# A change to a kernel

A Trainium2 kernel in raw Bass for eight cores. Each change is traced through the code before it is run; then its result is given, and at the end why.

## The inputs

From the reference program:

~~~python
kernel_name = 'mk_seq_preln_d1_jaxref_1024_73b811'
def setup_inputs(seed: int = 0):
    np.random.seed(seed)
    _w = jnp.asarray
    def _L0_attn_setup():
        import jax, jax.numpy as jnp
        import numpy as np
        B, S, D = (2, 2048, 1024)
        H, DH = (16, 64)
        WINDOW = 128
        key = jax.random.key(seed)
        k1, k2, k3 = jax.random.split(key, 3)
        x = jax.random.normal(k1, (B, S, D), dtype=jnp.float32)
        w_qkv = jax.random.normal(k2, (D, 3 * D), dtype=jnp.float32) * (1.0 / np.sqrt(D))
        w_out = jax.random.normal(k3, (D, D), dtype=jnp.float32) * (1.0 / np.sqrt(D))
        return {'x': x, 'w_qkv': w_qkv, 'w_out': w_out}
    _L0_attn_in = _L0_attn_setup()
    def _L0_ffn_setup():
        import jax, jax.numpy as jnp
        import numpy as np
        QB = 127.0
        EPS = 1e-05
        def _ste(x, q):
            return x + jax.lax.stop_gradient(q - x)
        def bitlinear(x, W, b):
            w_scale = jnp.clip(jnp.mean(jnp.abs(W)), EPS, None)
            Wq = _ste(W, jnp.clip(jnp.round(W / w_scale), -1.0, 1.0) * w_scale)
            x_scale = jnp.clip(jnp.max(jnp.abs(x), axis=-1, keepdims=True), EPS, None)
            xq = _ste(x, jnp.clip(jnp.round(x * (QB / x_scale)), -QB - 1.0, QB) * (x_scale / QB))
            return jnp.einsum('bnd,hd->bnh', xq, Wq) + b
        key = jax.random.key(seed)
        k0, k1, k2 = jax.random.split(key, 3)
        B, N, D = (8, 4096, 1024)
        H = int(D * 4.0)
        x = jax.random.normal(k0, (B, N, D), dtype=jnp.float32)
        W1 = jax.random.normal(k1, (H, D), dtype=jnp.float32) * 0.02
        b1 = jnp.zeros((H,), dtype=jnp.float32)
        W2 = jax.random.normal(k2, (D, H), dtype=jnp.float32) * 0.02
        b2 = jnp.zeros((D,), dtype=jnp.float32)
        return {'x': x, 'W1': W1, 'b1': b1, 'W2': W2, 'b2': b2}
    _L0_ffn_in = _L0_ffn_setup()
    _d = {
        "L0_attn_x": _L0_attn_in["x"],
        "L0_attn_w_qkv": _L0_attn_in["w_qkv"],
        "L0_attn_w_out": _L0_attn_in["w_out"],
        "L0_ffn_W1": _L0_ffn_in["W1"],
        "L0_ffn_b1": _L0_ffn_in["b1"],
        "L0_ffn_W2": _L0_ffn_in["W2"],
        "L0_ffn_b2": _L0_ffn_in["b2"],
    }
    _x0 = _d["L0_attn_x"]
    _d["L0_attn_x"] = jax.random.normal(jax.random.fold_in(jax.random.key(seed), 1), (16, 2048, 1024), dtype=_x0.dtype)
    del _x0
    return _d
~~~

## The kernel

This version passes the check below. Parts that the changes do not touch are left out, as marked.

~~~python
import numpy as np
import ml_dtypes
from contextlib import ExitStack
import concourse.bass as bass
import concourse.mybir as mybir
from concourse.bass_utils import run_bass_kernel_spmd
F32 = mybir.dt.float32
BF16 = mybir.dt.bfloat16
F16 = mybir.dt.float16
F8 = mybir.dt.float8e4
AF = mybir.ActivationFunctionType
ALU = mybir.AluOpType
AX = mybir.AxisListType
B, S, D = 16, 2048, 1024
NCORES = 8
SEQ_PC = B // NCORES
T = 128
TPS = S // T
DC = D // 128
HN, DH = 16, 64
HF = 4096
NEG = -1.0e9
RND = 1536.0
RNW = 192.0
BIG = 3.0e38
_SB_BASE = 16640
_SB_TOP = 229376
class Counts:
    def __init__(self):
        self.now = {}
        self.value = {}
        self.handle = {}
    def mark(self, kind, *key, n=1, ring=None):
        name = kind if ring is None else "%s_%d" % (kind, ring)
        self.now[name] = self.now.get(name, 0) + n
        self.value[(kind,) + key] = (name, self.now[name])
        return self.handle.get(name), n
    def at(self, kind, *key):
        name, v = self.value.get((kind,) + key, (None, 0))
        return self.handle.get(name), v
class Lane:
    def __init__(self, eng):
        self.e = eng
        self.met = {}
    def wait_ge(self, sem, value):
        if sem is not None and value > self.met.get(sem.name, 0):
            self.e.wait_ge(sem, value)
            self.met[sem.name] = value
    def hold(self, ins, sem, value):
        if sem is not None and value > self.met.get(sem.name, 0):
            ins._wait_ge(sem, value)
            self.met[sem.name] = value
        return ins
class Blank:
    def then_inc(self, sem, n):
        return self
    def op(self, *a, **k):
        return self
# ... lines 59 to 62 left out
def _plan(nt):
# ... lines 64 to 66 left out
    for i in range(28):
        tasks.append(("q1", i))
        tasks.append(("a2", i + 4))
    tasks += [("q1", i) for i in range(28, 32)]
    tasks += [("q2", i) for i in range(32)]
# ... lines 72 to 74 left out
    for j in range(7, nstep):
# ... lines 76 to 80 left out
        for _ in range(k):
            if n < ntask:
                at_step[j].append(n)
                n += 1
    assert n == ntask
    assert max(j for j in range(nstep) if at_step[j]) <= nstep - 10
    return tasks, at_step
def _build(nt):
    ntok = nt * T
# ... lines 90 to 93 left out
    x_d = nc.dram_tensor("xc", [ntok, D], F32, kind="ExternalInput").ap()
    wqkv_d = nc.dram_tensor("wqkv", [D, 3 * D], F32, kind="ExternalInput").ap()
    wout_d = nc.dram_tensor("wout", [D, D], F32, kind="ExternalInput").ap()
    w1_d = nc.dram_tensor("w1t", [D, HF], F32, kind="ExternalInput").ap()
    w2_d = nc.dram_tensor("w2t", [HF, D], F32, kind="ExternalInput").ap()
    b1_d = nc.dram_tensor("b1", [HF], F32, kind="ExternalInput").ap()
    b2_d = nc.dram_tensor("b2", [D], F32, kind="ExternalInput").ap()
    identb_d = nc.dram_tensor("identb", [128, 128], BF16, kind="ExternalInput").ap()
    masks_d = nc.dram_tensor("masks", [128, 384], F32, kind="ExternalInput").ap()
    y_d = nc.dram_tensor("y", [ntok, D], F32, kind="ExternalOutput").ap()
    x1_d = nc.dram_tensor("x1sp", [ntok, D], F32, kind="Internal").ap()
    cur = [_SB_BASE]
    def sb(name, n, dt, at=None):
        o = cur[0] if at is None else at
        o = (o + 31) & ~31
        h = nc._state.alloc_sbuf_tensor_at(name, [128, n], dt, offset=o)
        if at is None:
            cur[0] = o + n * mybir.dt.size(dt)
        return h.ap()
    identb = sb("identb", 128, BF16)
    masks = sb("masks", 384, F32)
# ... lines 115 to 141 left out
    kT = sb("kT", 3 * D, BF16)
    vh = [sb("vh%d" % i, D, BF16) for i in range(3)]
    msc_at = (cur[0] + 31) & ~31
    msc = [sb("msc%d" % i, D, F32) for i in range(2)]
    probs = [sb("probs%d" % i, D, BF16) for i in range(2)]
    PT_at = (cur[0] + 31) & ~31
    PT = [sb("PT%d" % i, D, BF16) for i in range(2)]
# ... lines 149 to 177 left out
    HT = [sb("HT%d" % i, 2 * D, BF16, at=qT_at + i * 4096) for i in range(4)]
    SX = [sb("SX%d" % i, 2 * D, BF16, at=msc_at + i * 4096) for i in range(3)]
# ... lines 180 to 183 left out
    def xo(t):
        return x1f[t % 2] if t >= nt - 2 else x1o[t % 2]
    tasks, at_step = _plan(nt)
    ntask = len(tasks)
    number = {k: n for n, k in enumerate(tasks)}
    step_of = {n: j for j in range(nstep) for n in at_step[j]}
    sum_step = {step_of[31] + 1: 0, step_of[91] + 1: 1}
    def slot(n):
        return n % 6 if n < 96 else n % 2
    before_in_slot = {}
    newest = {}
    for n in range(ntask):
        before_in_slot[n] = newest.get(slot(n))
        newest[slot(n)] = n
    rounded = [n for n in range(ntask) if tasks[n][0][0] == "q"]
    before_in_tern = {n: rounded[i - 2] for i, n in enumerate(rounded) if i >= 2}
    def task_src(n):
        kind, i = tasks[n]
        if kind in ("a1", "q1"):
            return w1_d[(i // 4) * 128:(i // 4 + 1) * 128,
                        (i % 4) * D:(i % 4 + 1) * D]
        return w2_d[i * 128:(i + 1) * 128, :]
    def is_q(n):
        return tasks[n][0][0] == "q"
    def pt_on_act(j):
        t, c = j // 4, j % 4
        return (c == 2 and any(is_q(n) for n in at_step[j])) or (t == lt and c < 2)
    bank_users = [("xlnT", 0), ("xlnT", 1), ("PT", 0)]
    for j in range(1, nstep):
        if j == 2:
            bank_users.append(("xlnT", 2))
        bank_users.append(("PT", j))
        if j - 1 in sum_step:
            bank_users.append(("ws0", sum_step[j - 1]))
    bank_users.append(("attnT", lt))
    tbank = {k: i % 2 for i, k in enumerate(bank_users)}
    tfreed = {k: bank_users[i - 2] for i, k in enumerate(bank_users) if i >= 2}
    pieces = []
    for g in range(3):
        for c in range(DC):
            pieces.append((wqkv_d[c * 128:(c + 1) * 128, g * D:(g + 1) * D],
                           wqkv[:, c * 3 * D + g * D:c * 3 * D + (g + 1) * D]))
    for c in range(DC):
        pieces.append((wout_d[c * 128:(c + 1) * 128, :],
                       wout[:, c * D:(c + 1) * D]))
    npc = len(pieces)
    def caster(i):
        if i >= 24 or (i >= 16 and i % 2):
            return "castG"
        return "castA" if i % 2 else "castV"
    def ubank(t, u):
        return (2, 3, 2, 3, 2, 3, 0, 1)[u] if t == 0 else u % 4
    MS = ("M4", "M3", "M1", "M2", "M5", "M6", "M7")
    INTO = {"M4": ((1, 0, 1), (0, 0, 1)), "M3": ((0, 1, 1), (1, 1, 1)),
# ... lines 238 to 240 left out
    NOUT = {}
# ... lines 242 to 244 left out
    USES = [("M3", "S1", "S6", "S5"), ("M5",), ("M2",),
            ("M4", "S1", "S7", "S2")]
    cnt = Counts()
    mark, at = cnt.mark, cnt.at
    with ExitStack() as ctx:
        def ps(name, n, dt):
            return ctx.enter_context(nc.psum_tensor(name, [128, n], dt)).ap()
# ... lines 252 to 258 left out
        def pe_program(pe):
            ffree = [None, None]
            ufree = [None] * 4
            def wait_key(key):
                if key is not None:
                    pe.wait_ge(*at(*key))
            def hold_key(m, key):
                if key is not None:
                    pe.hold(m, *at(*key))
            def x_pe(t):
                b = tbank["xlnT", t]
                pe.wait_ge(*at("const", "id"))
                for c in range(DC):
                    m = pe.e.transpose(out=tb[b][:, c * 128:(c + 1) * 128],
                                       in_=xln[:, c * 128:(c + 1) * 128],
                                       identity=identb)
                    if c == 0:
                        pe.hold(m, *at("xln", t))
                m.then_inc(*mark("X", t))
# ... lines 278 to 294 left out
            def v_pe_first(t):
                wait_key(ffree[0])
                wait_key(ffree[1])
                for c in range(DC):
                    pe.wait_ge(*at(caster(16 + c), 16 + c))
                    for half in range(2):
# ... lines 301 to 304 left out
                        if c == DC - 1:
                            m.then_inc(*mark("V", t, half))
                ffree[0] = ("vh", t, 0)
                ffree[1] = ("vh", t, 1)
            def v_pe(t, half):
                for c in range(DC):
                    o = c * 3 * D + 2 * D + half * 512
                    m = pe.e.matmul(out=fb[half],
                                    lhsT=xlnT[t % 2][:, c * 128:(c + 1) * 128],
                                    rhs=wqkv[:, o:o + 512],
                                    start=c == 0, stop=c == DC - 1)
                    if c == 0:
                        hold_key(m, ffree[half])
                m.then_inc(*mark("V", t, half))
                ffree[half] = ("vh", t, half)
            def keys_of(t, pr, lo):
                if t % TPS == 0:
                    return kT4[lo:lo + 64, t % 3, pr, :]
                s = t % 3
                if s == 0:
                    return kT4[lo:lo + 64, 0:3:2, pr, :]
                return kT4[lo:lo + 64, s - 1:s + 1, pr, :]
            def s_pe(j):
                t, c = j // 4, j % 4
                n = 128 if t % TPS == 0 else 256
                if j == 0:
                    pe.wait_ge(*at("kT", t, 0))
# ... lines 332 to 341 left out
                m.then_inc(*mark("S", j))
            def t_pe(j):
                nb = 1 if (j // 4) % TPS == 0 else 2
                b = tbank["PT", j]
                for hh in range(4):
                    for k in range(nb):
                        i = hh * 2 + k
                        m = pe.e.transpose(out=tb[b][:, i * 128:(i + 1) * 128],
                                           in_=probs[j % 2][:, i * 128:(i + 1) * 128],
                                           identity=identb)
                        if i == 0:
                            pe.hold(m, *at("EXP", j))
                m.then_inc(*mark("T", j))
            def av_pe(j):
                t, c = j // 4, j % 4
                if t % TPS == 0:
                    blocks = [t]
                elif t % 3 == 0:
                    blocks = [t, t - 1]
                else:
                    blocks = [t - 1, t]
                for hh in range(4):
                    h = 4 * c + hh
                    for k, bt in enumerate(blocks):
                        i = hh * 2 + k
                        m = pe.e.matmul(out=av[:, h * 64:(h + 1) * 64],
                                        lhsT=PT[j % 2][:, i * 128:(i + 1) * 128],
                                        rhs=vh[bt % 3][:, h * 64:(h + 1) * 64],
                                        start=k == 0, stop=k == len(blocks) - 1)
                        if hh == 0 and k == 0:
                            pe.hold(m, *at("PT", j))
                m.then_inc(*mark("AV", j))
            def o_pe(t, half, dst, free):
                pe.wait_ge(*at("attnT", t))
                if t == 0:
                    pe.wait_ge(*at("castG", 31))
                for c in range(DC):
                    o = c * D + half * 512
                    m = pe.e.matmul(out=dst, lhsT=attnT[:, c * 128:(c + 1) * 128],
                                    rhs=wout[:, o:o + 512],
                                    start=c == 0, stop=c == DC - 1)
                    if c == 0:
                        hold_key(m, free)
                m.then_inc(*mark("O", t, half))
            def at_pe(t):
                b = tbank["attnT", t]
                for c in range(DC):
                    m = pe.e.transpose(out=tb[b][:, c * 128:(c + 1) * 128],
                                       in_=attn[:, c * 128:(c + 1) * 128],
                                       identity=identb)
                    if c == 0:
                        pe.hold(m, *at("N", t, 1))
                m.then_inc(*mark("AT", t))
            def scale_pe(g):
                b = tbank["ws0", g]
                pe.wait_ge(*at("wsum", g))
                pe.e.matmul(out=tbf[b][:, 0:1], lhsT=ones,
                            rhs=wsc[:, 10 + g:11 + g], start=True,
                            stop=True).then_inc(*mark("WS", g))
            def w1_pe(t, u):
                b = ubank(t, u)
                pe.wait_ge(*at("xqT", t))
                for c in range(DC):
                    o = c * HF + u * 512
                    m = pe.e.matmul(out=ub[b], lhsT=xqT[t % 2][:, c * 128:(c + 1) * 128],
                                    rhs=W1q[:, o:o + 512],
                                    start=c == 0, stop=c == DC - 1)
                    if c == 0:
                        hold_key(m, ufree[b])
                m.then_inc(*mark("W1", t, u))
                ufree[b] = ("hb", t, u)
            def fill(t, c, h):
                if t == 0:
                    if c == 0:
                        v_pe(1, h)
                elif c == 2:
                    o_pe(t - 1, h, fb[h], ffree[h])
                    ffree[h] = ("R", t - 1, h)
                elif t < lt:
                    if c < 2:
                        qk_pe(t + 1, c, h)
                    else:
                        v_pe(t + 1, h)
                else:
                    u = {0: 0, 1: 2, 3: 4}[c] + h
                    ufree[2 + h] = ffree[h]
                    w1_pe(0, u)
                    ffree[h] = ufree[2 + h]
# ... lines 430 to 433 left out
                qk_pe(t, g, 1)
                if (t, g) == (0, 1):
                    s_pe(0)
            s_pe(1)
            t_pe(0)
            v_pe_first(0)
            for j in range(nstep):
                t, c = j // 4, j % 4
                if j and j + 1 < nstep:
                    s_pe(j + 1)
                if j == 2:
                    x_pe(2)
                fill(t, c, 0)
                if j >= 1:
                    av_pe(j - 1)
                    t_pe(j)
                fill(t, c, 1)
                if j - 1 in sum_step:
                    scale_pe(sum_step[j - 1])
            av_pe(nstep - 1)
            ufree[0] = ufree[1] = ("ttr", nstep - 1, 3)
            w1_pe(0, 6)
            w1_pe(0, 7)
            at_pe(lt)
            for h in range(2):
                o_pe(lt, h, av[:, h * 512:(h + 1) * 512], ("N", lt, 1))
            bfree = [("R", lt, 0), ("R", lt, 1), None, None]
            for k in bank_users:
                bfree[2 + tbank[k]] = k
            def hq_in(p, *quarters):
                for q in quarters:
                    for i in range(2):
                        pe.wait_ge(*at("hqT", 2 * p + q // 2, 2 * (q % 2) + i))
# ... lines 467 to 515 left out
        def dve_program(dv):
            def cast(i):
                dv.hold(dv.e.tensor_copy(out=pieces[i][1], in_=wst[i % 16]),
                        *at("wst", i)).then_inc(*mark("castV", i))
            def ln1_stats(t):
                c, x = lnc[t % 2], xr[t % 5]
                dv.hold(dv.e.bn_stats(out=c[:, 0:6], in_=x[:, 0:512]), *at("x", t))
                dv.e.bn_stats(out=c[:, 6:12], in_=x[:, 512:1024]).then_inc(
                    *mark("bn", t))
                dv.hold(dv.e.bn_aggr(out=c[:, 12:14], in_=c[:, 0:12]),
                        *at("bn", t)).then_inc(*mark("mv", t))
            def ttr(j):
                t, c = j // 4, j % 4
                n = 128 if t % TPS == 0 else 256
                if t % TPS == 0:
                    m = masks[:, 128:256]
                elif t % 3 == 0:
                    m = masks[:, 128:384]
                else:
                    m = masks[:, 0:256]
                dv.wait_ge(*at("const", "mask"))
                for pp in range(2):
                    for o in range(2):
                        hh = pp * 2 + o
                        col = 4 * c + hh
                        dv.hold(dv.e.tensor_tensor_reduce(
                            out=msc[j % 2][:, hh * 256:hh * 256 + n],
                            in0=sc[o][:, pp * 256:pp * 256 + n], in1=m,
                            scale=-0.125, scalar=BIG, op0=ALU.add, op1=ALU.min,
                            accum_out=cells[t % 2][:, col:col + 1]),
                            *at("S", j)).then_inc(*mark("ttr", j, hh))
            def pt_ev(j):
                b = tbank["PT", j]
                if (j // 4) % TPS == 0:
                    m = dv.e.tensor_copy(
                        out=PT[j % 2].rearrange("p (h n) -> p h n", h=4)[:, :, 0:128],
                        in_=tb[b].rearrange("p (h n) -> p h n", h=4)[:, :, 0:128])
                else:
                    m = dv.e.tensor_copy(out=PT[j % 2], in_=tb[b])
                dv.hold(m, *at("T", j)).then_inc(*mark("PT", j, ring=0))
            def norm(t, half):
                cl = cells[t % 2]
                r = cl[:, 32 + 8 * half:40 + 8 * half]
                dv.e.reciprocal(out=r, in_=cl[:, 16 + 8 * half:24 + 8 * half]
                                ).then_inc(*mark("rcp", t, half))
                dv.wait_ge(*at("rcp", t, half))
                dv.hold(dv.e.tensor_tensor(
                    out=attn[:, half * 512:(half + 1) * 512].rearrange(
                        "p (h d) -> p h d", h=8),
                    in0=av[:, half * 512:(half + 1) * 512].rearrange(
                        "p (h d) -> p h d", h=8),
                    in1=r.unsqueeze(2).to_broadcast([128, 8, 64]),
                    op=ALU.mult), *at("AV", 4 * t + 2 * half + 1)).then_inc(
                        *mark("N", t, half))
            def resid(t, half, src):
                x = xr[t % 5][:, half * 512:(half + 1) * 512]
                dv.hold(dv.e.scalar_tensor_tensor(
                    out=x, in0=src, scalar=1.0, in1=x, op0=ALU.mult, op1=ALU.add,
                    accum_out=rsum[:, 2 * t + half:2 * t + half + 1]),
                    *at("O", t, half)).then_inc(*mark("R", t, half))
            def ln2_sum(t):
                dv.hold(dv.e.tensor_tensor(out=rsum[:, 2 * t:2 * t + 1],
                                           in0=rsum[:, 2 * t:2 * t + 1],
                                           in1=rsum[:, 2 * t + 1:2 * t + 2],
                                           op=ALU.add),
                        *at("R", t, 1)).then_inc(*mark("rs", t))
                dv.hold(dv.e.tensor_scalar(out=nmean[:, t:t + 1],
                                           in0=rsum[:, 2 * t:2 * t + 1],
                                           scalar1=-1.0 / D, scalar2=None,
                                           op0=ALU.mult),
                        *at("rs", t)).then_inc(*mark("nmean", t))
            def abs_sum(n):
                kind, i = tasks[n]
                g = 0 if kind == "a1" else 1
                dv.hold(dv.e.tensor_reduce(out=absc[:, 32 * g + i:32 * g + i + 1],
                                           in_=stg[slot(n)], axis=AX.X, op=ALU.add,
                                           apply_absolute_value=True),
                        *at("stg", n)).then_inc(*mark("task", n, ring=0))
            def clamp(n):
                kind, i = tasks[n]
                if kind == "q1":
                    o = (i // 4) * HF + (i % 4) * D
                    dst = W1q[:, o:o + D]
                else:
                    dst = W2q[:, i * D:(i + 1) * D]
                w = tern[i % 2]
                dv.hold(dv.e.tensor_scalar(out=w, in0=w, scalar1=RNW + 1.0,
                                           scalar2=RNW - 1.0, op0=ALU.min,
                                           op1=ALU.max),
                        *at("task", n)).then_inc(*mark("ternc", n))
                dv.hold(dv.e.tensor_scalar(out=dst, in0=w, scalar1=-RNW, scalar2=None,
                                           op0=ALU.add, saturate=False),
                        *at("ternc", n)).then_inc(*mark("ternq", n))
            def scale_sum(g):
                dv.e.tensor_reduce(out=wsc[:, 10 + g:11 + g],
                                   in_=absc[:, 32 * g:32 * g + 32], axis=AX.X,
                                   op=ALU.add).then_inc(*mark("wsum", g))
            def scale(g):
                b, o = tbank["ws0", g], 5 * g
                dv.wait_ge(*at("WS", g))
                dv.e.tensor_scalar(out=wsc[:, o:o + 1], in0=tbf[b][:, 0:1],
                                   scalar1=1.0 / (HF * D), scalar2=1e-5,
                                   op0=ALU.mult, op1=ALU.max).then_inc(
                                       *mark("ws0", g))
                dv.wait_ge(*at("ws0", g))
                dv.e.reciprocal(out=wsc[:, o + 1:o + 2], in_=wsc[:, o:o + 1]
                                ).then_inc(*mark("rws", g))
                dv.e.tensor_scalar(out=wsc[:, o + 3:o + 4], in0=wsc[:, o:o + 1],
                                   scalar1=1.0 / 127.0, scalar2=None,
                                   op0=ALU.mult).then_inc(*mark("ws3", g))
# ... lines 626 to 630 left out
            def front_max(t):
# ... lines 632 to 637 left out
                dv.hold(dv.e.tensor_scalar(out=c[:, 1:2], in0=c[:, 0:1], scalar1=r2,
                                           scalar2=1e-5, op0=ALU.mult, op1=ALU.max),
                        *at("fm0", t)).then_inc(*mark("fm1", t))
                dv.hold(dv.e.reciprocal(out=c[:, 2:3], in_=c[:, 1:2]),
                        *at("fm1", t)).then_inc(*mark("fm2", t))
                dv.hold(dv.e.tensor_scalar(out=c[:, 3:4], in0=c[:, 2:3], scalar1=r2,
# ... lines 644 to 649 left out
            def front_q(t):
                if t:
                    dv.wait_ge(*at("xqT", t - 1))
                dv.hold(dv.e.tensor_scalar(out=xq, in0=x1f[t % 2],
                                           scalar1=fqc[t % 4][:, 3:4], scalar2=RND,
                                           op0=ALU.mult, op1=ALU.add),
                        *at("sq1", t)).then_inc(*mark("xqr", t))
                dv.hold(dv.e.tensor_scalar(out=xqb, in0=xq, scalar1=-RND,
                                           scalar2=None, op0=ALU.add),
                        *at("xqr", t)).then_inc(*mark("xq", t))
            def pre_gelu(t, u):
                dv.wait_ge(*at("b1", u // 2))
                if t == 0 and u >= 4:
                    dv.wait_ge(*at("gelu", t, u - 4))
                dv.hold(dv.e.scalar_tensor_tensor(
                    out=hb[u % 4], in0=ub[ubank(t, u)], scalar=fqc[t % 4][:, 4:5],
                    in1=b1s[u // 2][:, (u % 2) * 512:(u % 2 + 1) * 512],
                    op0=ALU.mult, op1=ALU.add), *at("W1", t, u)).then_inc(
                        *mark("hb", t, u))
            def hmax(t, r):
                dv.hold(dv.e.tensor_reduce(out=fhc[t % 4][:, r:r + 1],
                                           in_=hbuf[:, r * 1024:(r + 1) * 1024],
                                           axis=AX.X, op=ALU.max,
                                           apply_absolute_value=True),
                        *at("gelu", t, 2 * r + 1)).then_inc(*mark("hmax", t, r))
            def fh(t):
                c = fhc[t % 4]
                dv.hold(dv.e.tensor_reduce(out=c[:, 5:6], in_=c[:, 0:5], axis=AX.X,
                                           op=ALU.max),
                        *at("hmax", t, 3)).then_inc(*mark("fh0", t))
                dv.hold(dv.e.reciprocal(out=c[:, 6:7], in_=c[:, 5:6]),
                        *at("fh0", t)).then_inc(*mark("fh1", t))
                dv.hold(dv.e.tensor_scalar(out=c[:, 7:8], in0=c[:, 6:7],
# ... lines 683 to 725 left out
            def pair(p):
                pre = p < np_ - 1
                b, a = 2 * p + 3, 2 * p + 2
                return pre, a, b
            ln1_stats(0)
            cast(0)
# ... lines 732 to 746 left out
            for j in range(nstep):
# ... lines 748 to 754 left out
                elif late and c in (1, 2):
                    pre_gelu(0, 2 * c - 1)
                for n in at_step[j]:
                    if tasks[n][0][0] == "a" and tasks[n][1] % 2 == 0:
                        abs_sum(n)
                if c == 1:
                    for n in at_step[j]:
                        if is_q(n):
                            clamp(n)
                if c == 0 and t >= 1:
                    norm(t - 1, 1)
                if c == 2:
                    if t >= 1:
                        resid(t - 1, 0, fb[0])
                    norm(t, 0)
                if j and not pt_on_act(j):
                    pt_ev(j)
                if late and c < 2:
                    pre_gelu(0, 2 * c)
                if c != 1:
                    for n in at_step[j]:
                        if is_q(n):
                            clamp(n)
                if c == (1 if t else 0) and t + 2 < nt:
                    ln1_stats(t + 2)
                if j in sum_step:
                    scale_sum(sum_step[j])
                if j - 1 in sum_step:
                    scale(sum_step[j - 1])
                if t == nt - 2 and c == 1:
                    front_max(0)
# ... lines 786 to 816 left out
            for p in range(np_):
                a, b = 2 * p + 2, 2 * p + 3
                last, more = p == np_ - 1, p + 2 < np_
                if not last:
                    for t in (a, b):
                        for u in range(8):
                            pre_gelu(t, u)
                            if t == (a if p else b):
                                n = {1: "S1", 2: "S6", 3: "S2", 4: "S7",
                                     5 if p == 0 else 6: "S5"}.get(u)
                                if n is not None:
                                    asum(p, n)
                            if u % 2 == 1 and u >= 3:
# ... lines 830 to 852 left out
        def act_program(ac):
            def cast(i):
                ac.hold(ac.e.activation(out=pieces[i][1], in_=wst[i % 16],
                                        func=AF.Copy),
                        *at("wst", i)).then_inc(*mark("castA", i))
            def ln1_rstd(t):
                c = lnc[t % 2]
                ac.wait_ge(*at("konst"))
                ac.hold(ac.e.activation(out=c[:, 14:15], in_=c[:, 13:14], func=AF.Ln,
                                        bias=c_eps),
                        *at("mv", t)).then_inc(*mark("ln_a", t))
                ac.e.activation(out=c[:, 17:18], in_=c[:, 12:13], func=AF.Copy,
                                scale=-1.0).then_inc(*mark("ln_n", t))
                ac.hold(ac.e.activation(out=c[:, 15:16], in_=c[:, 14:15], func=AF.Exp,
                                        scale=-0.5),
                        *at("ln_a", t)).then_inc(*mark("ln_r", t))
                ac.hold(ac.e.activation(out=c[:, 16:17], in_=c[:, 17:18],
                                        func=AF.Identity, scale=c[:, 15:16]),
                        *at("ln_r", t)).then_inc(*mark("ln", t))
            def x_ev(t):
                ac.hold(ac.e.activation(out=xlnT[t % 2], in_=tb[tbank["xlnT", t]],
                                        func=AF.Copy),
                        *at("X", t)).then_inc(*mark("xlnT", t))
            def qk_ev(t, g, half):
                if g == 0:
                    dst = qT[t % 2][:, half * 512:(half + 1) * 512]
                else:
                    o = (t % 3) * D + half * 512
                    dst = kT[:, o:o + 512]
                ac.hold(ac.e.activation(out=dst, in_=fb[half], func=AF.Copy),
                        *at("QK", g, t, half)).then_inc(
                            *mark("kT" if g else "qT", t, half))
            def v_ev(t, half):
                ac.hold(ac.e.activation(out=vh[t % 3][:, half * 512:(half + 1) * 512],
                                        in_=fb[half], func=AF.Copy),
                        *at("V", t, half)).then_inc(*mark("vh", t, half))
            def ex(j, hh):
                t, c = j // 4, j % 4
                n = 128 if t % TPS == 0 else 256
                col = 4 * c + hh
                cl = cells[t % 2]
                m = ac.e.activation(out=probs[j % 2][:, hh * 256:hh * 256 + n],
                                    in_=msc[j % 2][:, hh * 256:hh * 256 + n],
                                    func=AF.Exp, bias=cl[:, col:col + 1],
                                    scale=-1.0, accum_out=cl[:, 16 + col:17 + col])
                ac.hold(m, *at("ttr", j, hh))
                if hh == 3:
                    m.then_inc(*mark("EXP", j))
            def pt_ev(j):
                b = tbank["PT", j]
                if (j // 4) % TPS == 0:
                    m = ac.e.activation(
                        out=PT[j % 2].rearrange("p (h n) -> p h n", h=4)[:, :, 0:128],
                        in_=tb[b].rearrange("p (h n) -> p h n", h=4)[:, :, 0:128],
                        func=AF.Copy)
                else:
                    m = ac.e.activation(out=PT[j % 2], in_=tb[b], func=AF.Copy)
                ac.hold(m, *at("T", j)).then_inc(*mark("PT", j, ring=1))
            def ln2_sq(t):
                if t == lt:
                    ac.wait_ge(*at("sq", t - 1))
                ac.hold(ac.e.activation(out=junk, in_=xr[t % 5], func=AF.Square,
                                        bias=nmean[:, t:t + 1],
                                        accum_out=ssq[:, t:t + 1]),
                        *at("nmean", t)).then_inc(*mark("sq", t))
            def ln2_rstd(g):
                t0, t1 = (0, nt - 4) if g == 0 else (nt - 4, nt)
                ac.e.activation(out=rstd2[:, t0:t1], in_=ssq[:, t0:t1], func=AF.Ln,
                                scale=1.0 / D, bias=c_eps).then_inc(
                                    *mark("rstd2a", g))
                ac.hold(ac.e.activation(out=rstd2[:, t0:t1], in_=rstd2[:, t0:t1],
                                        func=AF.Exp, scale=-0.5),
                        *at("rstd2a", g)).then_inc(*mark("rstd2", g))
            def abs_sum(n):
                kind, i = tasks[n]
                g = 0 if kind == "a1" else 1
                s = stg[slot(n)]
                ac.hold(ac.e.activation(out=s, in_=s, func=AF.Abs,
                                        accum_out=absc[:, 32 * g + i:32 * g + i + 1]),
                        *at("stg", n)).then_inc(*mark("task", n, ring=1))
            def at_ev(t):
                ac.hold(ac.e.activation(out=attnT, in_=tb[tbank["attnT", t]],
                                        func=AF.Copy),
                        *at("AT", t)).then_inc(*mark("attnT", t))
            def gelu(t, u):
                ac.hold(ac.e.activation(out=hbuf[:, u * 512:(u + 1) * 512],
                                        in_=hb[u % 4], func=AF.Gelu),
                        *at("hb", t, u)).then_inc(*mark("gelu", t, u))
            def rnd(t, r):
                if t >= 2:
                    ac.wait_ge(*at("hqT", t - 2, r))
                if t == 0:
                    ac.wait_ge(*at("O", lt, 1))
                ac.hold(ac.e.activation(out=hq[t % 2][:, r * 1024:(r + 1) * 1024],
                                        in_=hbuf[:, r * 1024:(r + 1) * 1024],
                                        func=AF.Identity, bias=c_rnd,
                                        scale=fhc[t % 4][:, 7:8]),
                        *at("fh", t)).then_inc(*mark("rnd", t, r))
                ac.hold(ac.e.activation(out=hqb[t % 2][:, r * 1024:(r + 1) * 1024],
                                        in_=hq[t % 2][:, r * 1024:(r + 1) * 1024],
                                        func=AF.Identity, bias=c_off),
# ... lines 954 to 978 left out
            for j in range(nstep):
                t, c = j // 4, j % 4
                late = t == lt
                if j == 1:
                    v_ev(1, 1)
                elif t >= 1 and c in (1, 2) and not late:
                    qk_ev(t + 1, c - 1, 1)
                elif t >= 2 and c == 0:
# ... lines 987 to 996 left out
                if j == 2:
                    x_ev(2)
                if j == 0:
                    v_ev(1, 0)
                elif t >= 1 and not late:
                    if c < 2:
                        qk_ev(t + 1, c, 0)
                    elif c == 3:
                        v_ev(t + 1, 0)
                for n in at_step[j]:
                    if tasks[n][0][0] == "a" and tasks[n][1] % 2 == 1:
                        abs_sum(n)
                if j and j + 1 < nstep:
                    ex(j + 1, 2)
                    ex(j + 1, 3)
                if j and pt_on_act(j):
                    pt_ev(j)
                if t == nt - 2 and c == 0:
                    ln2_rstd(0)
                if late and c == 2:
                    for u in range(4):
                        gelu(0, u)
            at_ev(lt)
            for u in range(4, 8):
                gelu(0, u)
            for t in range(1, nt):
                pend = t % 2 == 1 or t == 2
                if pend:
                    rnd(t - 1, 0)
                    rnd(t - 1, 1)
                for u in range(8):
                    if not pend or u >= 4:
                        gelu(t, u)
                    elif u < 2:
# ... lines 1031 to 1043 left out
        def pool_program(po):
            def cast(i):
                po.hold(po.e.tensor_scalar(out=pieces[i][1], in0=wst[i % 16],
                                           scalar1=1.0, scalar2=0.0, op0=ALU.mult,
                                           op1=ALU.add),
                        *at("wst", i)).then_inc(*mark("castG", i))
            def xln_(t):
                c = lnc[t % 2]
                if t == 1 or t == 2:
                    po.wait_ge(*at("xlnT", t - 1))
                po.hold(po.e.tensor_scalar(out=xln, in0=xr[t % 5],
                                           scalar1=c[:, 15:16], scalar2=c[:, 16:17],
                                           op0=ALU.mult, op1=ALU.add),
                        *at("ln", t)).then_inc(*mark("xln", t))
            def round_up(n):
                kind, i = tasks[n]
                g = 0 if kind == "q1" else 1
                po.wait_ge(*at("rws", g))
                if n in before_in_tern:
                    po.wait_ge(*at("ternq", before_in_tern[n]))
                po.hold(po.e.tensor_scalar(out=tern[i % 2], in0=stg[slot(n)],
                                           scalar1=wsc[:, 5 * g + 1:5 * g + 2],
                                           scalar2=RNW, op0=ALU.mult, op1=ALU.add),
                        *at("stg", n)).then_inc(*mark("task", n, ring=2))
            def spill(t):
                po.wait_ge(*at("R", t, 1))
                po.e.dma_start(out=x1_d[t * T:(t + 1) * T, :], in_=xr[t % 5]
                               ).then_inc(*mark("spill", t, n=16, ring=t % 5))
            def front(t):
                x = x1f[t % 2]
                po.hold(po.e.tensor_scalar(out=x, in0=x, scalar1=1.0,
                                           scalar2=nmean[:, t:t + 1], op0=ALU.mult,
                                           op1=ALU.add),
                        *at("x1", t)).then_inc(*mark("xc", t))
            def add_bias(t):
                x = xo(t)
                po.wait_ge(*at("b2"))
                if t < nt - 2:
                    po.wait_ge(*at("S5", t // 2))
                po.hold(po.e.tensor_tensor(out=x, in0=x, in1=b2b, op=ALU.add),
                        *at("xo", t)).then_inc(*mark("xbias", t))
            def blk(i, j, c):
                return W3[:, 16 * i + 4 * c:16 * i + 4 * c + 4,
                          512 * j:512 * j + 512]
            def wsum(name, c):
                def new(x):
                    return x[:, c * 2048:(c + 1) * 2048].rearrange(
                        "p (k n) -> p k n", k=4)
                o, a, b, f = {
# ... lines 1093 to 1102 left out
                elif name == "X6":
                    po.wait_ge(*at("X3", c))
                    po.wait_ge(*at("O", lt, 1))
                    po.wait_ge(*at("AV", nstep - 1))
                    po.wait_ge(*at("AT", lt))
                    po.wait_ge(*at("xq", 3))
# ... lines 1109 to 1171 left out
        def sp_program(sp):
            def load_x(t):
                if t >= 5:
                    sp.wait_ge(*at("spill", t - 5))
                    sp.wait_ge(*at("sq", t - 5))
                sp.e.dma_start(out=xr[t % 5], in_=x_d[t * T:(t + 1) * T, :]
                               ).then_inc(*mark("x", t, n=16, ring=t % 5))
            def piece_load(i):
                if i >= 16:
                    sp.wait_ge(*at(caster(i - 16), i - 16))
                sp.e.dma_start(out=wst[i % 16], in_=pieces[i][0]).then_inc(
                    *mark("wst", i, n=16, ring=i % 16))
            def transposed(x):
                return x.rearrange("p (c k) -> p c k", c=8)
            def x_tr(t):
                sp.wait_ge(*at("xln", t))
                sp.e.dma_start_transpose(out=transposed(xlnT[t % 2]), in_=xln
                                         ).then_inc(
                                             *mark("xlnT", t, n=16, ring=t % 2))
            def at_tr(t):
                sp.wait_ge(*at("N", t, 1))
                sp.e.dma_start_transpose(out=transposed(attnT), in_=attn).then_inc(
                    *mark("attnT", t, n=16, ring=0))
            def task_load(n):
                if before_in_slot[n] is not None:
                    sp.wait_ge(*at("task", before_in_slot[n]))
                else:
                    sp.wait_ge(*at("castG", 31))
                sp.e.dma_start(out=stg[slot(n)], in_=task_src(n)).then_inc(
                    *mark("stg", n, n=16, ring=slot(n)))
            todo = list(range(ntask))
            def issued(n):
                return step_of[n] if not is_q(n) else step_of[n] - 1
            def loads(j, early):
                while todo:
                    b = before_in_slot[todo[0]]
                    if b is not None and not (issued(b) < j or
                                              issued(b) == j and not early):
                        break
                    task_load(todo.pop(0))
            def load_x1(t):
                if t < 2:
                    sp.wait_ge(*at("spill", nt - 5 + t))
                    sp.wait_ge(*at("sq", nt - 5 + t))
                else:
                    sp.wait_ge(*at("xq", t - 2))
                sp.wait_ge(*at("spill", t))
                sp.e.dma_start(out=x1f[t % 2], in_=x1_d[t * T:(t + 1) * T, :]
                               ).then_inc(*mark("x1", t, n=16, ring=t % 2))
            def load_xo(t):
                if t < 2:
                    sp.wait_ge(*at("spill", nt - 2 + t))
                    sp.wait_ge(*at("sq", nt - 2 + t))
                elif t >= nt - 2:
                    sp.wait_ge(*at("xq", t))
                else:
                    sp.wait_ge(*at("y", t - 2, 0))
                    sp.wait_ge(*at("y", t - 2, 1))
                sp.wait_ge(*at("spill", t))
                sp.e.dma_start(out=xo(t), in_=x1_d[t * T:(t + 1) * T, :]).then_inc(
                    *mark("xo", t, n=16, ring=t % 2 + (0 if t >= nt - 2 else 2)))
            def load_bias(i):
                if i == 4:
                    sp.wait_ge(*at("V", lt, 1))
                    sp.e.dma_start(out=b2b, in_=b2_d.partition_broadcast(128)
                                   ).then_inc(*mark("b2", n=16))
                    return
                if i:
                    sp.wait_ge(*at("V", lt, 1))
                else:
                    sp.wait_ge(*at("ternq", ntask - 1))
                sp.e.dma_start(out=b1s[i],
                               in_=b1_d[i * D:(i + 1) * D].partition_broadcast(128)
                               ).then_inc(*mark("b1", i, n=16, ring=i))
            def xt(t):
                sp.wait_ge(*at("xq", t))
                if t >= 2:
                    sp.wait_ge(*at("W1", t - 2, 7))
                else:
                    sp.wait_ge(*at("V", nt - 2 + t, 1))
                sp.e.dma_start_transpose(out=transposed(xqT[t % 2]), in_=xqb
                                         ).then_inc(
                                             *mark("xqT", t, n=16, ring=t % 2))
            def tq(t, r):
                q, p = (t % 2) * 2 + r // 2, t // 2
# ... lines 1257 to 1260 left out
                else:
                    sp.wait_ge(*at("S", nstep - 1))
                    sp.wait_ge(*at("AV", nstep - 1))
                sp.e.dma_start_transpose(
                    out=transposed(HT[q][:, (r % 2) * 1024:(r % 2 + 1) * 1024]),
                    in_=hqb[t % 2][:, r * 1024:(r + 1) * 1024]).then_inc(
                        *mark("hqT", t, r, n=16, ring=(t % 2) * 4 + r))
            def store(t, n):
                sp.wait_ge(*at("out", t, n, NOUT[t % 2, n]))
                sp.e.dma_start(out=y_d[t * T:(t + 1) * T, n * 512:(n + 1) * 512],
                               in_=xo(t)[:, n * 512:(n + 1) * 512]).then_inc(
                                   *mark("y", t, n, n=16, ring=(t % 2) * 2 + n))
            load_x(0)
            sp.e.dma_start(out=identb, in_=identb_d).then_inc(
                *mark("const", "id", n=16))
            for i in range(8):
                piece_load(i)
                if i == 3:
                    load_x(1)
            sp.wait_ge(*at("const", "id"))
            sp.e.dma_start(out=masks, in_=masks_d).then_inc(
                *mark("const", "mask", n=16))
            for i in range(8, 24):
                piece_load(i)
            load_x(2)
            for i in range(24, 32):
                piece_load(i)
            load_x(3)
            load_x(4)
            for j in range(nstep):
                t, c = j // 4, j % 4
                if j == 5 or (c in (1, 3) and todo and todo[0] >= 96):
                    loads(j, True)
                if c == 2 and 1 <= t and t + 2 < nt:
                    x_tr(t + 2)
                if c == 0 and t >= 1:
                    at_tr(t - 1)
                    if 2 <= t and t + 3 < nt:
                        load_x(t + 3)
                    if j > 5:
                        loads(j, False)
                if c == 2 and j > 5:
                    loads(j, False)
                if t == nt - 3 and c == 3:
                    load_x1(0)
                    load_bias(0)
                if t == nt - 2 and c == 1:
# ... lines 1308 to 1321 left out
            for p in range(np_):
                a, b = 2 * p + 2, 2 * p + 3
                last, more = p == np_ - 1, p + 2 < np_
                if more:
# ... lines 1326 to 1329 left out
                    load_x1(b + 2)
                elif not last:
                    load_xo(2 * p)
                    load_xo(2 * p + 1)
# ... lines 1334 to 1339 left out
                if more:
                    xt(a + 2)
                if not last:
                    tq(b, 2)
                    tq(b, 3)
# ... lines 1345 to 1350 left out
                store(2 * p + 1, 0)
                if not last:
                    tq(a, 2)
                    tq(a, 3)
# ... lines 1355 to 1363 left out
        cnt.handle = {name: ctx.enter_context(nc.semaphore(name))
# ... lines 1365 to 1372 left out
    mybir.codegen_inst_isa_subclasses(nc)
    return nc
def _consts():
    identb = np.eye(128, dtype=ml_dtypes.bfloat16)
    a = np.arange(128)[:, None]
    b = np.arange(128)[None, :]
    m_prev = np.where(b > a, 0.0, NEG).astype(np.float32)
    m_cur = np.where(b <= a, 0.0, NEG).astype(np.float32)
    masks = np.concatenate([m_prev, m_cur, m_prev], axis=1)
    return identb, np.ascontiguousarray(masks)
_NC_CACHE = {}
def kernel(L0_attn_x, L0_attn_w_qkv, L0_attn_w_out, L0_ffn_W1, L0_ffn_b1,
# ... lines 1385 to 1392 left out
    identb, masks = _consts()
    nt = SEQ_PC * TPS
    if nt not in _NC_CACHE:
        _NC_CACHE[nt] = _build(nt)
    nc = _NC_CACHE[nt]
    in_maps = []
    for c in range(NCORES):
        xs = np.ascontiguousarray(
            x[c * SEQ_PC:(c + 1) * SEQ_PC].reshape(SEQ_PC * S, D))
        in_maps.append({
            "xc": xs, "wqkv": wqkv, "wout": wout, "w1t": w1t, "w2t": w2t,
            "b1": b1, "b2": b2, "identb": identb,
            "masks": masks,
        })
    res = run_bass_kernel_spmd(nc, in_maps, core_ids=list(range(NCORES)))
    return np.concatenate(
        [r["y"].reshape(SEQ_PC, S, D) for r in res.results], axis=0)
~~~

## The check

Each version is built for the chip and then run in the instruction-level simulator with its race detector on. The run must end, and the outputs must be finite and agree with the reference within bounds. A version can fail by a data race, a semaphore race, a deadlock, NaN or inf, wrong values, a read of memory that it has not written, or a refusal by the build. The simulator fills memory that was never written with NaN and refuses most reads of bytes that still belong to an earlier tile.

## Change 1, to the kernel above

~~~diff
--- before.py
+++ after.py
@@ -205,6 +205,8 @@
         return w2_d[i * 128:(i + 1) * 128, :]
     def is_q(n):
         return tasks[n][0][0] == "q"
+    def pt_dma(j):
+        return (j // 4) % TPS != 0 and j % 4 in (1, 3)
     def pt_on_act(j):
         t, c = j // 4, j % 4
         return (c == 2 and any(is_q(n) for n in at_step[j])) or (t == lt and c < 2)
@@ -212,7 +214,8 @@
     for j in range(1, nstep):
         if j == 2:
             bank_users.append(("xlnT", 2))
-        bank_users.append(("PT", j))
+        if not pt_dma(j):
+            bank_users.append(("PT", j))
         if j - 1 in sum_step:
             bank_users.append(("ws0", sum_step[j - 1]))
     bank_users.append(("attnT", lt))
@@ -360,6 +363,9 @@
                     blocks = [t, t - 1]
                 else:
                     blocks = [t - 1, t]
+                if pt_dma(j):
+                    pe.wait_ge(*at("vh", t, 1))
+                    pe.wait_ge(*at("N", t - 1, c // 2))
                 for hh in range(4):
                     h = 4 * c + hh
                     for k, bt in enumerate(blocks):
@@ -446,7 +452,8 @@
                 fill(t, c, 0)
                 if j >= 1:
                     av_pe(j - 1)
-                    t_pe(j)
+                    if not pt_dma(j):
+                        t_pe(j)
                 fill(t, c, 1)
                 if j - 1 in sum_step:
                     scale_pe(sum_step[j - 1])
@@ -767,7 +774,7 @@
                     if t >= 1:
                         resid(t - 1, 0, fb[0])
                     norm(t, 0)
-                if j and not pt_on_act(j):
+                if j and not pt_on_act(j) and not pt_dma(j):
                     pt_ev(j)
                 if late and c < 2:
                     pre_gelu(0, 2 * c)
@@ -891,6 +898,8 @@
                 n = 128 if t % TPS == 0 else 256
                 col = 4 * c + hh
                 cl = cells[t % 2]
+                if j >= 2 and pt_dma(j - 2):
+                    ac.wait_ge(*at("PT", j - 2))
                 m = ac.e.activation(out=probs[j % 2][:, hh * 256:hh * 256 + n],
                                     in_=msc[j % 2][:, hh * 256:hh * 256 + n],
                                     func=AF.Exp, bias=cl[:, col:col + 1],
@@ -1009,7 +1018,7 @@
                 if j and j + 1 < nstep:
                     ex(j + 1, 2)
                     ex(j + 1, 3)
-                if j and pt_on_act(j):
+                if j and pt_on_act(j) and not pt_dma(j):
                     pt_ev(j)
                 if t == nt - 2 and c == 0:
                     ln2_rstd(0)
@@ -1188,6 +1197,13 @@
                 sp.e.dma_start_transpose(out=transposed(xlnT[t % 2]), in_=xln
                                          ).then_inc(
                                              *mark("xlnT", t, n=16, ring=t % 2))
+            def p_tr(j):
+                sp.wait_ge(*at("EXP", j))
+                sp.wait_ge(*at("AV", j - 2))
+                sp.e.dma_start_transpose(out=transposed(PT[j % 2]), in_=probs[j % 2]
+                                         ).then_inc(
+                                             *mark("PT", j, n=16,
+                                                   ring=2 + j // 2 % 2))
             def at_tr(t):
                 sp.wait_ge(*at("N", t, 1))
                 sp.e.dma_start_transpose(out=transposed(attnT), in_=attn).then_inc(
@@ -1289,6 +1305,8 @@
             load_x(4)
             for j in range(nstep):
                 t, c = j // 4, j % 4
+                if pt_dma(j):
+                    p_tr(j)
                 if j == 5 or (c in (1, 3) and todo and todo[0] >= 96):
                     loads(j, True)
                 if c == 2 and 1 <= t and t + 2 < nt:
~~~

### Trace

1. The hunks, in order.
 - `pt_dma(j)`: true for c = 1, 3 in tiles with t % 16 != 0 (j = 5, 7, 9, ..., 63, 69, ...).
 - `bank_users`: such j no longer take a bank of `tb`; `tbank` shifts.
 - `av_pe`: adds waits on `vh` (t,1) and `N` (t-1,c//2).
 - PE loop: `t_pe(j)` goes for such j, and with it the PE wait on `EXP` j.
 - DVE and ACT loops: `pt_ev(j)` goes, and with it the wait on `T` j.
 - `ex`: waits `PT` j-2 before rewriting `probs[j % 2]`.
 - `p_tr`: SP transposes `probs[j % 2]` into `PT[j % 2]`, semaphores PT_2 and PT_3, 16 each.
 - SP loop: `p_tr(j)` comes first in step j.

2. Is the DMA operand legal and of the same shape? `transposed` gives 8 blocks of 128 columns; `probs` is [128,1024] BF16, so block i lands transposed at columns 128i, as `t_pe` did for i = hh*2+k. The Trainium skill (DMA page) asks for a 2-byte dtype, an SBUF destination and an HWDGE queue, and warns of silent corruption when two streams transpose at once. All printed transposes are issued from SP, one stream. Legal.

3. Do PT_2 and PT_3 have ambiguous waits? j = 5 uses ring 2, 7 ring 3, 9 ring 2. `p_tr(9)` waits `AV` 7; PE ran `av_pe(5)` before `av_pe(7)`, and `av_pe(5)` held on `PT` 5. So the count stands at 16 before the next 16 begins. ACT waits on `PT` 5 in `ex(7)`, and `p_tr(9)` needs `EXP` 9, later on ACT. Each value has one meaning.

4. Are `probs` and `PT` safe? `ex(7)` waits for `PT` 5 before overwriting `probs[1]`. `p_tr(5)` waits `AV` 3, the last reader of `PT[1]`. At the boundary, `ex(65)` waits `PT` 63, and `pt_ev(65)` follows `T` 65, which PE issues after `av_pe(63)`. At the end `AV` 127 implies `PT` 127. These four places close.

5. Do the `tb` banks still alternate safely? In t >= 1 the users are j = 4, 6, 8, ...; a bank returns after two users, and `av_pe(4)` has held on `PT` 4 before `t_pe(8)`. `ws0` keeps its place in the order PE issues. `bfree` ends on `PT` 126 and `attnT` 31. No skipped key is looked up by a printed line.

6. Does `av_pe` overwrite `av` before `norm` read it? For c = 0, `pt_ev(4t)` on DVE follows `norm(t-1, 0)`. For c = 1 and 3 in the DMA tiles the new `N` waits cover it. For c = 2 with eviction on ACT, `av_pe(4t)` already held on `PT` 4t, and DVE issued `norm(t-1, 1)` before it. In the last tile `PT` 126 is on DVE after `norm(30, 1)`. The new `vh` wait is met by an ACT step already reached, so it makes no cycle.

7. What else did the removed waits on `EXP` j and `T` j order? One candidate is `msc[j % 2]`. `ex(j)` on ACT reads it; `ttr(j+2)` on DVE writes it (`out=msc[j % 2][...]`). The printed `ttr` holds only on `at("S", j)`. Nothing in `ttr` waits for `EXP`. Before the change DVE had `pt_ev(j)`, waiting `T` j, which waited `EXP` j; PE also waited `EXP` j in `t_pe(j)` before issuing `s_pe(j+2)` in step j+1. Both links are gone for odd j.

8. Is there a substitute for c = 1, say j = 5 against `ttr(7)`? In PE step 5, `fill(1,1,1)` runs `qk_pe(2,1,1)`, on the bank that ACT's `qk_ev(2,0,1)` empties at the start of ACT step 5, after `ex(5,3)` of ACT step 4. If the left-out body of `qk_pe` holds on that eviction, as the reuse needs, `s_pe(7)` in PE step 6 comes after it. That link saves c = 1.

9. Is there one for c = 3, j = 7 against `ttr(9)`? `ex(7,2)` and `ex(7,3)` are issued in ACT step 6. `s_pe(9)` is issued first in PE step 8. PE's printed waits up to there:
 - step 6: `t_pe(6)` holds on `EXP` 6, from ACT step 5, before `ex(7,3)`;
 - step 7: `v_pe(2,0)` and `v_pe(2,1)` hold `ffree`, which c = 2 set to `("R", 0, h)`, a DVE count;
 - step 7: `av_pe(6)` holds `PT` 6. Steps below 7 have no tasks, so `pt_on_act(6)` is false and DVE does `pt_ev(6)` after `T` 6, again `EXP` 6 only;
 - `t_pe(7)`, the old `EXP` 7 wait, is skipped.
 So `S` 9 does not imply `EXP` 7.

10. Does DVE itself learn of `ex(7)` by another way? `pt_ev(7)` is skipped. `resid(0, ...)` waits `O`, issued in PE step 6. `abs_sum` waits a load. `norm(1,1)` in step 8 waits `AV` 7, which does imply `PT` 7 and `EXP` 7, but the `ttr` calls of the loop are in left-out lines; the printed loop from `elif late` on, `norm` included, has none, so they stand either above it or at the far end of the step. ACT calls `ex(j + 1, ...)` in step j, so it expects `ttr(j + 1)` early in that step. With `ttr(9)` above `norm(1,1)`, no printed link orders `ex(7,hh)` reading `msc[1]` before `ttr(9,hh)` writing it. The body of `s_pe` is partly left out; a wait on `EXP` there is not shown, and the waits it needs for its own banks are on `ttr`.

11. A second removed link: `scale_sum` reads all of `absc[:, 32*g:32*g+32]` with no wait. Task 31 is `abs_sum` on ACT, in step `step_of[31]`, ahead of `ex(j, 2)` of the next step number. DVE used to see it through `pt_ev(j)`, which precedes `scale_sum` in step j. If `step_of[31] + 1` is odd and in a DMA tile, that link is lost too. The step depends on left-out lines of `_plan`; this stays possible only.

12. Was `xln` also dependent on the lost waits? `ln1_stats(t+2)` at c = 1 follows `pt_ev(4t)`, whose `T` comes after `qk_pe(t+1,0,0)` used the transposed copy. That one closes.

13. Weighing: semaphore counts, shapes, `probs`, `PT` and `av` are guarded. The first fault met is the write of `msc[1]` by `ttr(9)` against the read by `ex(7)`, repeated at later DMA steps with c = 3 wherever DVE evicts the preceding c = 2 and a `ttr(j + 2)` follows; the DVE may normally be later in time, but no wait orders them. The forecast is a data race, with the left-out loop lines as the main doubt.

Verdict before the run: it fails with a data race (chance of passing: 23 in 100).

### Result

The version failed with a data race.

~~~text
RaceCondition: Single-core race (core 0)
WRITE(msc1_99) without proper synchronization with prior op READ(msc1_99) which is Activation instruction #72, but this WRITE is only synchronized with Activation instructions through #67.
Prior Instruction I-13946 : ACT Activation wait:S[ttr]>=29 out=[dt.bfloat16@probs1_101_set:[[1024, 128], [1, 256]], dt.float32@cells1_52_set+28:[[48, 128], [1, 1]]] in=[dt.float32@msc1_99_set:[[1024, 128], [1, 256]], dt.float32@cells1_52_set+12:[[48, 128], [1, 1]], -1, 0] func=ActivationFunctionType.Exp 
Current Instruction I-11477 : DVE TENSOR_TENSOR_REDUCE_ADD_MIN wait:S[S]>=10 out=[dt.float32@msc1_99_set:[[1024, 128], [1, 256]], dt.float32@cells0_51_set+4:[[48, 128], [1, 1]]] in=[dt.float32@sc0_set:[[512, 128], [1, 256]], dt.float32@masks_44_set:[[384, 128], [1, 256]], 300000000000000000000000000000000000000, -0.125] isa_opcode=174 verify=True op_name=TENSOR_TENSOR_REDUCE_ADD_MIN rd1_en=True subdim=0 shape=CustomDveShape.TTSS imm2=0.0 row=1 perf_max=0 stateful=False 
~~~

## Trying a fix

Steps 9 and 10 found it. `wait:S[S]>=10` and `cells0+4` mark `ttr(9, 0)`; `wait:S[ttr]>=29` and `cells1+12` mark `ex(7, 0)`, ACT #72, against #67 known. DVE needs `EXP` 7 itself; the sums read by `norm` and `scale_sum` leaned likewise on `pt_ev`.

~~~diff
--- before.py
+++ after.py
@@ -542,4 +542,6 @@
                     m = masks[:, 0:256]
                 dv.wait_ge(*at("const", "mask"))
+                if j >= 2 and pt_dma(j - 2):
+                    dv.wait_ge(*at("EXP", j - 2))
                 for pp in range(2):
                     for o in range(2):
@@ -564,4 +566,5 @@
                 cl = cells[t % 2]
                 r = cl[:, 32 + 8 * half:40 + 8 * half]
+                dv.wait_ge(*at("EXP", 4 * t + 2 * half + 1))
                 dv.e.reciprocal(out=r, in_=cl[:, 16 + 8 * half:24 + 8 * half]
                                 ).then_inc(*mark("rcp", t, half))
@@ -615,4 +618,6 @@
                         *at("ternc", n)).then_inc(*mark("ternq", n))
             def scale_sum(g):
+                for i in (30, 31):
+                    dv.wait_ge(*at("task", number["a%d" % (g + 1), i]))
                 dv.e.tensor_reduce(out=wsc[:, 10 + g:11 + g],
                                    in_=absc[:, 32 * g:32 * g + 32], axis=AX.X,
~~~

`ttr(j)` now follows every read of `msc[j % 2]` by `ex(j - 2)`. `norm` waits for its ACT sums; `scale_sum` waits for the last `abs_sum` of both engines. All these counts come from earlier work, so a deadlock is unlikely. The remaining risk is a left-out line that leaned on `T` or `PT` of an odd step, above all near 127. A pass is likelier than not. Chance of passing: 77 in 100.

The patched version passed the check.

The pass confirms that the wait on `EXP` closes the reported race without a deadlock; it was not run on a chip. The fault is cured and the DMA transposes stay. `ttr(j)` can no longer start before `ex(j - 2)` ends after a DMA step. The waits in `norm` and `scale_sum` guard orders that no run tested alone; for `scale_sum` the need rests on left-out lines of `_plan`.

## Why change 1 failed

The rule comes from the code: when one engine reads a buffer and another writes it next, a wait, or a chain of waits through other engines, must order the write after the read. `ttr` holds only on `*at("S", j)`. Before the change, `t_pe(j)` held on `EXP` j ahead of `s_pe(j + 2)`, and `pt_ev(j)` on `T` j; the first guards `probs` and the second the bank of `tb`, and together they ordered `msc` in passing.

On a chip nothing holds DVE back either. The Trainium skill's architecture page says engines synchronise only through semaphores, so a late `ex(7,0)` would read the scores of `ttr(9)`. That is not run; the slack may usually hide it.

The trace in hindsight. The forecast before the run was right. Steps 7 and 9 decided it. The message settles step 10's doubt about left-out lines: neither the placement of `ttr` nor `s_pe` orders `ttr(9)` after `ex(7)`.

False details:
- Step 5, "In t >= 1 the users are j = 4, 6, 8": tile 16 also keeps 65 and 67.
- Step 6, "`pt_ev(4t)` on DVE": 124 is on ACT; `PT` 122 covers `norm(30,0)`.
- Step 7, "gone for odd j": 1, 3, 65 and 67 keep them.
- Step 8, "That link saves c = 1": at t = 31 the fill is `w1_pe(0,3)`; `PT` 124 on ACT serves. Elsewhere it rests on left-out `qk_pe`.
- Step 9, "PE's printed waits up to there": the list omits the waits of `o_pe` and `av_pe(5)` in step 6; by the message none of them reaches `ex(7,0)`.

Missed: the `reciprocal` in `norm` reads `cells` with no wait; the patched version guards it. It also guards step 11's `absc`, with the DVE's own `abs_sum` 30 beside the ACT's 31; no run shows whether either order alone would have failed.

To carry over. When an eviction moves from PE and DVE to a DMA, list every wait those removed instructions carried. For each buffer they ordered in passing, among them `msc`, `cells` and `absc`, find a remaining wait, direct or through other engines, between its reader and writer.
